# A change to a kernel

A Trainium2 kernel in raw Bass. Each change is traced through the code before it is run; then its result is given, and at the end why.

## The inputs

The reference program's inputs, by name, type and shape:

~~~text
x: float32 [4, 64, 400, 400]
L0_conv_w_center: float32 [2, 64]
L0_conv_w_step: float32 [2, 64]
L0_conv_w_prob: float32 [1, 64]
L1_conv_w_center: float32 [2, 64]
L1_conv_w_step: float32 [2, 64]
L1_conv_w_prob: float32 [1, 64]
~~~

## The kernel

This version passes the check below. Parts that the changes do not touch are left out, as marked.

~~~python
import numpy as np
import concourse.bass as bass
from concourse import mybir
from contextlib import ExitStack
F32 = mybir.dt.float32
F16 = mybir.dt.float16
BF16 = mybir.dt.bfloat16
I32 = mybir.dt.int32
ALU = mybir.AluOpType
ACT = mybir.ActivationFunctionType
AX = mybir.AxisListType
N, C, H, W = 4, 64, 400, 400
HW = H * W
PX = 128
CH2 = 2 * C
STRIP = 100
STRIPS = W // STRIP
BLK = 50
BROWS = H // BLK
BPX = BROWS * W
NB = 2 * BLK
TILES = BLK
COLS = BPX // PX
NEARBY = [8, 8, 4, 4]
BLANKS = 6
HELD = 4
HALF = BROWS // 2
CGROUPS = BROWS // HALF
QUAD = 32
TURNED = [(j, min(4, COLS - j)) for j in range(0, COLS, 4)]
PIECES = [(0, 2), (2, 4), (4, 7)]
LATECOLS = 100
STAGE = 16
KEYRUN = 50
KEYS = HW // PX
KRUNS = KEYS // KEYRUN
REACH = [1, 5]
RMAX = REACH[-1]
SIDES = [2 * r + 1 for r in REACH]
MAGIC = 8389632.0
TBLK = 4
TROWS = H // TBLK
SLOTS = 128
TURNS = SLOTS // 8
OWN = 1 << 27
BASE = 1 << 29
OWNED = float(np.array([BASE | OWN], np.int32).view(np.float32)[0])
GROUP = 4
DEPTH = 16
AHEAD = 4
COPYROWS = 16
NPE = 1 + 4 + 2 * STRIPS + 1 + 1
def grid_lines():
    s = np.arange(H, dtype=np.float32)
    g = np.float32(2) * s / np.float32(H - 1) - np.float32(1)
    x = (g + np.float32(1)) * np.float32(0.5) * np.float32(H - 1)
    d = x - s
    fix = {int(y): int(y) + (1 if d[y] > 0 else -1) for y in np.nonzero(d)[0]}
    return fix, {y: abs(d[y]) for y in fix}
FIX, WEIGHT = grid_lines()
def column_runs():
    left, runs = set(FIX), []
    while left:
        best = (0, 0, 0, 0)
        for y in sorted(left):
            for step in range(1, 13):
                n = 1
                while y + n * step in left and FIX[y + n * step] - y - n * step == FIX[y] - y:
                    n += 1
                if n > best[2]:
                    best = (y, step, n, FIX[y] - y)
        runs.append(best)
        left -= {best[0] + k * best[1] for k in range(best[2])}
    return runs
RUNS = column_runs()
NFIX = len(FIX)
INNER = [[y for y in sorted(FIX) if y // BROWS == t == FIX[y] // BROWS] for t in range(TILES)]
EARLY = {y // BROWS: y for y in FIX if FIX[y] // BROWS < y // BROWS}
LATE = {FIX[y] // BROWS: y for y in FIX if FIX[y] // BROWS > y // BROWS}
GROUPS = len(TURNED) * TILES + len(LATE)
# ... lines 81 to 102 left out
BATCHES = [[batches(t, most) for t in range(TILES)] for most in NEARBY]
WEIGHED = [[len(b[t]) if INNER[t] or t in LATE or t + 1 in LATE or t + 1 in EARLY else 0 for t in range(TILES)] for b in BATCHES]
BLENDED = [[len(b[t]) if INNER[t] or t in EARLY else 0 for t in range(TILES)] for b in BATCHES]
def turned_before(u, t):
    return u * GROUPS + len(TURNED) * t + sum(k < t for k in LATE)
def counted(marks, u, t):
    return sum(map(sum, marks[:u])) + sum(marks[u][:t])
def constants():
# ... lines 111 to 121 left out
    weights = np.array([WEIGHT[y + j * step] for y, step, n, _ in RUNS for j in range(n)], np.float32)
    halves = np.zeros((HALF, 6, HALF, 128), np.float32)
    for r in range(HALF):
        halves[r, :3, r, :C] = 1
        halves[r, 3:, r, C:] = 1
    halves = halves.reshape(6 * HALF, HALF * 128)
    return {
        "c_ident": np.eye(128, dtype=np.float32),
        "c_grid": blk,
        "c_halves": halves,
        "c_where": np.ascontiguousarray(where),
        "c_cols": np.ascontiguousarray(cols),
# ... lines 134 to 136 left out
def build(nc, x, weights, const, out):
    ctx = ExitStack()
    with ctx:
        def sb(name, shape, dt=F32):
            return ctx.enter_context(nc.sbuf_tensor(name, shape, dt))
        def sem(name):
            return ctx.enter_context(nc.semaphore(name))
        def dram(name, shape, dt=F32):
            return nc.dram_tensor(name, shape, dt, kind="Internal").ap()
# ... lines 146 to 149 left out
        convs = [dram(f"conv{i}", (10, HW)) for i in range(4)]
        gates = [dram(f"gate{i}", (H, 6, W), BF16) for i in range(4)]
        codemap = dram("codemap", (2, H + 2 * BROWS, W), F16)
        farmap = dram("farmap", (2, HW))
        farsrc = dram("farsrc", (2, HW))
        srcmap = dram("srcmap", (2, HW))
        moved = dram("moved", ((KEYS + 7) // 8, 128, STAGE * C))
        ident = sb("ident", [128, 128])
        minus = sb("minus", [128, 128])
        ident16 = sb("ident16", [128, 128], BF16)
        halves = sb("halves", [QUAD + 6 * HALF, HALF * 128], BF16)[QUAD:, :]
        grid = sb("grid", [128, BROWS + W + 2 + STAGE])
        iota32 = grid[:, BROWS:BROWS + W]
        w_conv = [sb(f"w_conv{l}", [128, QUAD]) for l in range(2)]
        half = sb("half", [128, 1])
# ... lines 165 to 171 left out
        INDEX, ARENA = 22244, 48724
        arena = sb("arena", [128, ARENA])
        used = [INDEX]
        def again(at, size, parts=128, dt=F32, first=0):
            words = size if dt in (F32, I32) else (size + 1) // 2
            a = arena[first:first + parts, at:at + words]
            return a if dt == F32 else a.bitcast(dt)
        def part(size, parts=128, dt=F32):
            a = again(used[0], size, parts, dt)
            used[0] += size if dt in (F32, I32) else (size + 1) // 2
            assert used[0] <= ARENA, used[0]
            return a
        def rows_part(at):
            return again(at, STRIPS * HALF * CH2, STRIP).rearrange("p (q r c) -> p q r c", r=HALF, c=CH2)
# ... lines 186 to 196 left out
        used[0] += W
        gate = [part(W) for _ in range(2)]
        sweep_at = used[0]
        T_WORDS = max(TURNED[b - 1][0] + TURNED[b - 1][1] - TURNED[a][0] for a, b in PIECES) * CH2
# ... lines 201 to 203 left out
        t_out += [again(rows_at[0] + BROWS * NFIX + a * T_WORDS, T_WORDS) for a in range(2)]
        htmp += [again(conv_at - (a + 1) * W, W) for a in range(2)] + gate
        assert BROWS * NFIX + 2 * T_WORDS + 2 * W <= 2 * STRIPS * HALF * CH2
        wtmp.append(again(rows_at[0], BROWS * NFIX).rearrange("p (r n) -> p r n", n=NFIX))
# ... lines 208 to 216 left out
        s_rows = [rows_part(a) for a in rows_at]
        gates_in = [again(a, W, 6 * HALF, BF16, QUAD) for a in gates_at]
        used[0] = 0
        c0m, c1m, s0m, s1m = (part(BPX, NB) for _ in range(4))
# ... lines 221 to 249 left out
        ps = ctx.enter_context(nc.psum_tensor("ps", [128, 8, 512], F32))
# ... lines 251 to 259 left out
        s_sxp = sem("s_sxp")
        s_gate = sem("s_gate")
        s_gcopy = sem("s_gcopy")
        s_mix = sem("s_mix")
        s_y = sem("s_y")
        s_wsub = [sem(f"s_wsub{k}") for k in range(2)]
# ... lines 266 to 273 left out
        s_kept = sem("s_kept")
        s_own = {e: sem(f"s_own_{e}") for e in ("sp", "pool", "dve")}
        def alone(eng, name):
            eng.sem_inc(s_own[name], 1)
        X = [x.rearrange("n c p -> (n c) p"), y1.rearrange("n c p -> (n c) p"), out.rearrange("n c p -> (n c) p")]
        with nc.Block() as block:
            @block.sync
            def _(sp):
                sp.dma_start(ident[:, :], const["c_ident"]).then_inc(s_const, 16)
                sp.dma_start(grid[:, :], const["c_grid"]).then_inc(s_const, 16)
                sp.dma_start(halves32, const["c_halves"]).then_inc(s_const, 16)
                sp.dma_start(lweight[:, :], const["c_weight"]).then_inc(s_const, 16)
                with nc.allow_non_contiguous_dma(reason="1280 weights"):
                    for l in range(2):
                        for i in range(2):
                            for kind in range(3):
                                for o in range(2 if kind < 2 else 1):
                                    sp.dma_start(w_conv[l][i * C:(i + 1) * C, 5 * i + 2 * kind + o:5 * i + 2 * kind + o + 1],
                                                 weights[3 * l + kind][o:o + 1, :].rearrange("o c -> c o")).then_inc(s_const, 16)
                sp.wait_ge(s_init, 1)
                for i in range(2):
                    for r in (0, H + RMAX):
                        sp.dma_start(codemap[i, r:r + RMAX, :], zrow).then_inc(s_const, 16)
                sp.wait_ge(s_const, 16 * 28)
            @block.vector
            def _(dve):
                nc.vector.memset(half[:, :], -0.5)
                nc.vector.memset(one[:, :], 1.0)
                nc.vector.memset(zrow, 0.0).then_inc(s_init, 1)
                dve.wait_ge(s_const, 16 * 28)
                for l in range(2):
                    for i in range(2):
                        nc.vector.memset(w_conv[l][(1 - i) * C:(2 - i) * C, 5 * i:5 * i + 5], 0.0)
                    nc.vector.memset(w_conv[l][:, 10:], 0.0)
                nc.vector.tensor_copy(halves, halves32)
                nc.vector.tensor_copy(ident16[:, :], ident[:, :])
                nc.vector.tensor_scalar(minus[:, :], ident[:, :], -1.0, None, ALU.mult).then_inc(s_init, 1)
                dve.wait_ge(s_init, 2)
        s_maps = sem("s_maps")
# ... lines 313 to 332 left out
        s_gld = [sem(f"s_gate_ld{a}") for a in range(3)]
# ... lines 334 to 336 left out
        def indices(u, cuts):
# ... lines 338 to 354 left out
            OFFSETS = SIDE * SIDE
            j0 = sum(SIDES[a // 2] ** 2 * (BROWS // 2) for a in range(u))
            STEPS = 2 * 2 + 15 + 16 * 2 + 1 + 4
            MSTEPS = 31 if sparse else 32
            PAST = 2 * HW if sparse else 4 * HW
            T = tables[u]
# ... lines 361 to 363 left out
            def m3(t):
                return t.rearrange("p (r w) -> p r w", w=W)
            def each(t):
                return [t[i * BLK:(i + 1) * BLK, :] for i in range(2)]
            def after(eng, clock, name):
                while clock[0] <= born[name]:
                    yield
                eng.wait_ge(s_v, mark[name])
            def blanks(count):
                for _ in range(count):
                    yield
            def vector(dve, clock):
                n = [steps["v"]]
                V = nc.vector
                def note(ins, name=None):
                    ins.then_inc(s_v, 1)
                    n[0] += 1
                    if name:
                        mark[name], born[name] = n[0], clock[0]
                def step(ins, name=None):
                    note(ins, name)
                    dve.wait_ge(s_v, n[0])
                def piece(ins, name=None):
                    note(ins, name)
                    yield
                    dve.wait_ge(s_v, n[0])
                def pieces(op, name=None):
                    for a in range(cuts):
                        size = BROWS // cuts
                        note(op(slice(a * size * W, (a + 1) * size * W), slice(a * size, (a + 1) * size)), name)
                        yield
                        dve.wait_ge(s_v, n[0])
# ... lines 396 to 403 left out
                yield from pieces(lambda c, r: V.tensor_copy(parts[2][:, c], z[:, c]), "gate")
# ... lines 405 to 488 left out
                def divide(link, row, col, number):
                    link(V.tensor_scalar(row, number, 0.5, 1.0 / W, ALU.add, ALU.mult))
                    link(V.tensor_scalar(row, row, 0.5, MAGIC, ALU.subtract, ALU.subtract))
                    link(V.tensor_scalar(row, row, MAGIC, None, ALU.add))
                    link(V.scalar_tensor_tensor(col, row, -float(W), number, ALU.mult, ALU.add))
# ... lines 494 to 497 left out
                with dve.Fori(0, rounds) as o:
                    k = [0]
                    def link(ins):
                        ins.then_inc(s_oct, 1)
                        k[0] += 1
                        dve.wait_ge(s_oct, o * STEPS + k[0])
                        if k[0] < 4:
                            alone(dve, "dve")
# ... lines 506 to 522 left out
                    assert k[0] == STEPS, k[0]
                    def one_hot(g):
                        h = hot[g % 2]
                        V.tensor_scalar(h[0], iota, row[:, g:g + 1], None, ALU.is_equal)
                        V.tensor_scalar(h[1], iota, row[:, g:g + 1], 1024.0, ALU.is_equal, ALU.mult)
                        V.tensor_scalar(h[2], iota, col[:, g:g + 1], lo[:, g:g + 1], ALU.is_equal, ALU.mult)
                        V.tensor_scalar(h[3], iota, col[:, g:g + 1], hi[:, g:g + 1], ALU.is_equal, ALU.mult).then_inc(s_hot, 1)
                    one_hot(0)
                    for g in range(16):
# ... lines 532 to 535 left out
                        for h in range(TBLK // 2) if g % 2 else ():
                            i, two = g // 2 * (TBLK // 2) + h, slice(2 * h, 2 * h + 2)
                            dve.wait_ge(s_put, o * (16 * TBLK) + g * TBLK + 2 * h + 2)
                            if i >= 2:
                                dve.wait_ge(s_max, o * (4 * TBLK) + i - 1)
                            V.tensor_tensor(far[:, g // 8, two], far[:, g // 8, two], ps[0:TROWS, two, 0:W], ALU.max).then_inc(s_max, 1)
                    dve.wait_ge(s_max, o * (4 * TBLK) + 4 * TBLK)
                step(V.memset(cnt, 0.0), "fartable")
# ... lines 544 to 629 left out
                    def link(ins):
                        ins.then_inc(s_lst2, 1)
                        k[0] += 1
                        dve.wait_ge(s_lst2, o * MSTEPS + k[0])
                        if k[0] < 4:
                            alone(dve, "dve")
# ... lines 636 to 653 left out
            def scalar(act, clock):
                cv = convs[u].rearrange("(i m) (b e) -> i m b e", i=2, b=BLK)
                for i in range(2):
                    act.dma_start(each(z)[i], cv[i, 4]).then_inc(s_zld, 16)
                act.dma_start(iota, const["c_iota"]).then_inc(s_maps, 16)
                yield
                for i in range(2):
                    for m, t in enumerate((c0m, c1m, s0m, s1m)):
                        act.dma_start(each(t)[i], cv[i, m]).then_inc(s_maps, 16)
                yield
                act.wait_ge(s_zld, (u + 1) * 32)
                nc.scalar.activation(z, z, ACT.Sigmoid).then_inc(s_zact, 1)
                yield
                act.wait_ge(s_zact, 2 * u + 1)
                nc.scalar.activation(z, z, ACT.Square, bias=half[0:NB, 0:1]).then_inc(s_zact, 1)
                yield from after(act, clock, "gate")
                for i in range(2):
                    for j, t in enumerate((near, *hit)):
                        act.dma_start(gates[u][:, 3 * i + j, :].rearrange("(b r) w -> b r w", r=BROWS),
                                      m3(each(t.bitcast(BF16))[i])).then_inc(s_gatest, 16)
                yield from after(act, clock, "code")
                for i in range(2):
                    act.dma_start(codemap[i, RMAX:RMAX + H, :].rearrange("(b r) w -> b (r w)", r=BROWS),
                                  each(code)[i]).then_inc(s_codest, 16)
                yield from after(act, clock, "halo")
                yield from blanks(8)
                act.wait_ge(s_codest, (u + 1) * 16 * 2)
                for i in range(2):
                    for m in range(3):
                        rows = min(BROWS, BROWS + 2 * RMAX - m * BROWS)
                        act.dma_start(halo[i * BLK:(i + 1) * BLK, m * BROWS:m * BROWS + rows, RMAX:RMAX + W],
                                      codemap[i, m * BROWS:m * BROWS + H, :].rearrange("(b r) w -> b r w", r=BROWS)[:, 0:rows]
                                      ).then_inc(s_halo, 16)
                yield
                for i in range(2):
                    act.dma_start(farmap[i].rearrange("(b e) -> b e", b=BLK), each(s1m)[i]).then_inc(s_farst, 16)
                yield from blanks(8)
                act.wait_ge(s_farst, u * 16 * 4 + 16 * 2)
                def keymaps(m):
                    act.dma_start(where, const["c_where"]).then_inc(s_keys, 16)
                    for i in range(2):
                        act.dma_start(key[:, i, :].rearrange("p (k e) -> p k e", e=KEYRUN),
                                      m[i].rearrange("(k p e) -> p k e", p=128, e=KEYRUN)).then_inc(s_keys, 16)
                keymaps(farmap)
                yield from after(act, clock, "fartable")
                for i in range(2):
                    act.dma_start(farsrc[i].rearrange("(b t w) -> t b w", b=TBLK, w=W), far[:, i]).then_inc(s_farst, 16)
                if not sparse:
                    act.dma_start(cols32, const["c_cols"]).then_inc(s_cols, 16)
                yield from blanks(7)
                act.wait_ge(s_farst, (u + 1) * 16 * 4)
                for i in range(2):
                    act.dma_start(each(s1m)[i], farsrc[i].rearrange("(b e) -> b e", b=BLK)).then_inc(s_farld, 16)
                yield from after(act, clock, "src")
                for i in range(2):
                    act.dma_start(srcmap[i].rearrange("(b e) -> b e", b=BLK), each(c0m if sparse else c1m)[i]).then_inc(s_srcst, 16)
                yield from blanks(7)
                act.wait_ge(s_srcst, (u + 1) * 16 * 2)
                keymaps(srcmap)
            def tensor(pe, clock):
                for a in range(BROWS // 2):
                    if a:
# ... lines 716 to 725 left out
                yield from after(pe, clock, "cmax0")
                nc.tensor.transpose(ps[0:1, 0, 0:128], small[:, 12, 2:3], ident[:, :]).then_inc(s_pe, 1)
                if u < 3:
                    yield from after(pe, clock, "octs0")
# ... lines 730 to 738 left out
                with pe.Fori(0, rounds) as o:
                    for h in range(8):
                        if h == 0:
                            pe.wait_ge(s_oct, o * STEPS + mark["listed"])
                        if h >= 2:
                            pe.wait_ge(s_oct, o * STEPS + mark["listed"] + 4 * (h - 1))
                        for e in range(2):
                            g, at = 2 * h + e, e * PX
# ... lines 747 to 751 left out
                    for g in range(16):
                        pe.wait_ge(s_hot, o * 16 + g + 1)
                        h = hot[g % 2]
                        for b in range(TBLK):
# ... lines 756 to 758 left out
                            nc.tensor.matmul(acc, h[0][:, b * TROWS:(b + 1) * TROWS], h[2], start=g % 2 == 0, stop=False)
                            nc.tensor.matmul(acc, h[1][:, b * TROWS:(b + 1) * TROWS], h[3], start=False, stop=g % 2 == 1).then_inc(s_put, 1)
                    pe.wait_ge(s_max, o * (4 * TBLK) + 4 * TBLK)
                if not sparse:
                    yield from after(pe, clock, "list")
                    for a in range(12):
                        if a >= 2:
                            yield from after(pe, clock, f"fill{a - 2}")
                        for j in range(HALF):
                            to = slice(j * NB, (j + 1) * NB)
                            if a < 4:
                                at = (a % 2 * HALF + j) * SLOTS
                                last = nc.tensor.transpose(ps[:, a % 2, to], (lsrc, lpos)[a // 2][:, at:at + SLOTS], ident[0:NB, 0:NB])
                            else:
                                at = (a % 2 * HALF + j) * W + (a - 4) // 2 * STRIP
                                last = nc.tensor.transpose(ps[0:STRIP, a % 2, to], c0m[:, at:at + STRIP], ident[0:NB, 0:NB])
                        last.then_inc(s_pe, 1)
                    yield from after(pe, clock, "fill10")
                    nc.tensor.matmul(ps[:, 0, 0:NB], flag[0:NB, 0:1].to_broadcast([NB, 128]), ident[0:NB, 0:NB],
                                     start=True, stop=True).then_inc(s_pe, 1)
                yield from after(pe, clock, "cmax1")
                nc.tensor.transpose(ps[0:1, 0, 0:128], small[:, 12, 2:3], ident[:, :]).then_inc(s_pe, 1)
            def gpsimd(pool, clock):
                rows = T.rearrange("h w (i c) -> (h w i) c", i=2)
# ... lines 783 to 806 left out
                with pool.Fori(0, rounds) as o:
# ... lines 808 to 817 left out
                    alone(pool, "pool")
            return vector, scalar, tensor, gpsimd, born
        def sweep(k, u_mix, u_tab, u_idx, pace=1.0, spell=0, shift=0, follows=None, begun=(0, 0)):
            mixing, tabling = u_mix is not None, u_tab is not None
            listed = mixing and u_mix >= 2
            behind = 1 if mixing else 0
            ROUNDS = TILES + (2 if tabling else 1)
            FR = 4 if tabling else 3
            RR = 3 if listed else 2
            GB = 2 if listed else 1
            SB = 4 if listed else 2
            CB = 1 if mixing else 2
            WB = 1 if mixing else 2
            BLENDAT = 2 if mixing else 3
            TR, CR = 2 if mixing else 4, len(c_out)
            def slot(t):
                return (t + shift) % FR
            f0, r0, y0, t0 = (list(counts[name]) for name in ("f", "rows", "y", "t"))
            for t in range(TILES):
                counts["f"][slot(t)] += 1
                counts["y"][slot(t)] += int(mixing)
            for n in range(2 * TILES):
                counts["rows"][n % RR] += int(mixing)
            for n in range(TILES * len(PIECES)):
                counts["t"][n % TR] += int(tabling)
            if u_idx is not None:
                vector, scalar, tensor, gpsimd, born = indices(u_idx, 2 if mixing else 1)
            else:
                vector = scalar = tensor = gpsimd = lambda eng, clock: iter(())
                born = {}
            owner = {}
            if mixing:
                lm, rm = u_mix // 2, slice(u_mix % 2 * CH2, u_mix % 2 * CH2 + CH2)
                rows = tables[u_mix].rearrange("h w (i c) -> (h w i) c", i=2)
                dense = tables[u_mix].rearrange("(q p) h c -> p q h c", p=STRIP)
                if listed:
                    dense = doubles[u_mix].rearrange("s (q p) h c -> p (s q) h c", p=STRIP)
                    gidx, gcol, keep = lists[u_mix]
            if tabling:
                lt = u_tab // 2
                flat = tables[u_tab].rearrange("h w c -> (h w) c").rearrange("(g p k) c -> g p (k c)", p=PX, k=COLS)
            source = X[u_mix // 2 if mixing else 0]
            rs = slice((u_mix if mixing else u_tab) % 2 * CH2, (u_mix if mixing else u_tab) % 2 * CH2 + CH2)
            def here(t):
                return 0 <= t < TILES
            def tile(t):
                return f[slot(t)]
            def loaded(eng, t):
                eng.wait_ge(s_fld[slot(t)], (f0[slot(t)] + t // FR + 1) * 16)
            def px(t):
                return slice(t * BPX, (t + 1) * BPX)
            def lifted(r):
                return listed and u_idx is None and r % 2 == 1
            def sums(r):
                return (4, 5, 2, 3)[r % SB]
            def turns_at(r):
                return {4: [0], 5: [1, 2], 6: [3, 4], 7: [5, 6]}.get(r, [])
            def owned(t):
                if u_idx is None and not mixing:
                    return "pool" if t % 2 else "dve"
                now = (t + behind) * BROWS + BLENDAT
                if u_idx == 0 and t % 3 == 0:
                    return "dve"
                return "dve" if "moved" in born and now <= born["moved"] + BROWS * spell else "pool"
            def blended(eng, t):
                n = u_tab * TILES + t
                eng.wait_ge(s_wb[n % 2], n // 2 + 1)
            def blend_columns(eng, E, t, part=len(RUNS)):
                n = u_tab * TILES + t
                cols = tile(t).rearrange("p (r w) -> p r w", w=W)
                tmp = wtmp[t % WB]
# ... lines 889 to 914 left out
            with nc.Block() as block:
                @block.vector
                def _(dve):
                    V = nc.vector
                    def one_hot(m):
                        V.tensor_scalar(oneh[m % 2][:, 0, :], iota32, gcol[:, 2 * m:2 * m + 1], None,
                                        ALU.is_equal).then_inc(s_onehot, 1)
                    def hide(m):
                        t, r, j = m // BROWS, m % BROWS, m // HALF
                        if m % HALF == 0:
                            dve.wait_ge(s_rld[j % RR], (r0[j % RR] + j // RR + 1) * 16)
                        s = s_rows[j % RR][:, :, m % HALF, :].rearrange("p q (e c) -> p q e c", e=2)
                        h = keep[:, t, :].rearrange("p (q r e) -> p q r e", r=BROWS, e=2)[:, :, r, :]
                        V.tensor_tensor(s, s, h.unsqueeze(3).to_broadcast([STRIP, STRIPS, 2, C]), ALU.mult).then_inc(s_kept, 1)
                    def mix(t, r):
                        done = (u_mix * TILES + t) * BROWS + r + 1
                        m = t * BROWS + r
                        if listed:
                            if m == 0:
                                for a in range(AHEAD):
                                    hide(a)
                                if u_idx is None:
                                    one_hot(0)
                            if u_idx is None and m + 1 < H:
                                one_hot(m + 1)
                            if m + AHEAD < H:
                                hide(m + AHEAD)
                        d, g, y = ps[:, sums(r), 0:W], gate[r % 2], tile(t)[:, r * W:(r + 1) * W]
                        if r == 0:
                            loaded(dve, t)
                        dve.wait_ge(s_sxp, done)
                        dve.wait_ge(s_gcopy, done)
                        if lifted(r):
                            V.tensor_tensor(d, d, y, ALU.subtract).then_inc(s_less, 1)
                            less[0] += 1
                            dve.wait_ge(s_less, less[0])
                        V.tensor_tensor(d, d, g, ALU.mult).then_inc(s_mix, 1)
                        dve.wait_ge(s_mix, done)
                        V.tensor_tensor(y, y, d, ALU.add).then_inc(s_y, 1)
                    def blend_rows(t, b):
# ... lines 955 to 990 left out
                    for t in range(ROUNDS):
                        for r in range(BROWS):
                            now = clock[0] = t * BROWS + r
                            if mixing and here(t):
                                mix(t, r)
                            if r == BLENDAT and tabling and here(t - behind):
                                owner[t - behind] = owned(t - behind)
                                if owner[t - behind] == "dve":
                                    part = 10 if mixing else len(RUNS)
                                    columns = blend_columns(dve, V, t - behind, part)
                            next(columns, None)
                            if not mixing:
                                for _ in columns:
                                    pass
                            if r in (2, 3) and mixing and tabling and here(t - 2):
                                for b in ((0,) if r == 2 else (1, 2)):
                                    blend_rows(t - 2, b)
                            if r == 3 and not mixing and here(t - 1):
                                for b in range(3):
                                    blend_rows(t - 1, b)
                            for _ in range(int((now + 1) * pace) - int(now * pace)):
                                next(work, None)
                    for _ in work:
                        clock[0] += 1
                @block.sync
                def _(sp):
                    def load_rows(u, j, ring, strips):
                        whole = tables[u].rearrange("(q p) h c -> p q h c", p=STRIP)
                        if u >= 2:
                            whole = doubles[u].rearrange("s (q p) h c -> p (s q) h c", p=STRIP)
                        sp.dma_start(s_rows[j % ring], whole[:, strips, j * HALF:(j + 1) * HALF, :]).then_inc(s_rld[j % ring], 16)
                        sp.dma_start(gates_in[j % ring], gates[u][j * HALF:(j + 1) * HALF].rearrange("r k w -> (r k) w")).then_inc(s_gld[j % ring], 16)
                    def strips_of(u):
                        if u < 2:
                            return slice(0, STRIPS)
                        return bass.ds(sp.value_load(flagis[u % 2][0:1, 0:1], min_val=0, max_val=STRIPS), STRIPS)
                    def left(t):
                        if tabling:
                            sp.wait_ge(s_xpose, turned_before(u_tab, t) + len(TURNED))
                        else:
                            sp.wait_ge(s_yst[slot(t)], (y0[slot(t)] + t // FR + 1) * 32)
                        alone(sp, "sp")
                    strips = strips_of(u_mix) if mixing else None
                    for t in range(TILES):
                        if t >= begun[0]:
                            if t >= FR:
                                left(t - FR)
                            sp.dma_start(tile(t), source[rs, px(t)]).then_inc(s_fld[slot(t)], 16)
                        for j in (2 * t, 2 * t + 1) if mixing else ():
                            if j < begun[1]:
                                continue
                            if j >= RR:
                                sp.wait_ge(s_sxp, u_mix * H + HALF * (j - RR + 1))
                                alone(sp, "sp")
                            load_rows(u_mix, j, RR, strips)
                    if follows:
                        mixed, tabled_next, ring, place = follows
                        half = (mixed if mixed is not None else tabled_next) % 2 * CH2
                        origin = X[mixed // 2 if mixed is not None else 0][half:half + CH2, :]
                        def next_tile(t):
                            left(max(n for n in range(TILES) if slot(n) == (t + place) % ring))
                            sp.dma_start(f[(t + place) % ring], origin[:, px(t)]).then_inc(s_fld[(t + place) % ring], 16)
                        next_tile(0)
                        if mixing:
                            sp.wait_ge(s_sxp, (u_mix + 1) * H)
                            sp.wait_ge(s_path, u_idx)
                            alone(sp, "sp")
                            ahead = strips_of(mixed)
                            for j in range(2):
                                load_rows(mixed, j, 3 if mixed >= 2 else 2, ahead)
                        next_tile(1)
                @block.gpsimd
                def _(pool):
                    clock = [0]
                    work = gpsimd(pool, clock)
                    if tabling:
                        for t in range(TILES):
                            if owner[t] == "pool":
                                for _ in blend_columns(pool, nc.gpsimd, t):
                                    pass
                            clock[0] = (t + behind + 1) * BROWS + BLENDAT
                            next(work, None)
                    if listed:
                        for g in range(H // GROUP):
                            if g >= DEPTH // GROUP:
                                pool.wait_ge(s_sxp, u_mix * H + GROUP * (g + 1) - DEPTH)
                                alone(pool, "pool")
                            for m in range(GROUP * g, GROUP * (g + 1)):
                                for e in range(2):
                                    pool.indirect_dma_start(
                                        got[:, m % DEPTH, e * C:(e + 1) * C], None, rows,
                                        bass.IndirectOffsetOnAxis(ap=gidx[:, 2 * m + e:2 * m + e + 1], axis=0)
                                        ).then_inc(s_gath[g % (DEPTH // GROUP)], 16)
                            clock[0] = GROUP * g + GROUP - 1
                            next(work, None)
                    clock[0] = 10 ** 9
                    for _ in work:
                        pass
                    if u_idx:
                        pool.sem_inc(s_path, 1)
                @block.tensor
                def _(pe):
                    def row(t, r):
                        n = u_mix * TILES + t
                        m, R = t * BROWS + r, n * BROWS + r
                        j = m // HALF
                        if m % HALF == 0:
                            pe.wait_ge(s_gld[j % RR], (r0[j % RR] + j // RR + 1) * 16)
                        if m >= GB:
                            pe.wait_ge(s_gcopy, R - GB + 1)
                        nc.tensor.matmul(ps[:, 6 + r % GB, 0:W], halves[:, m % HALF * 128:(m % HALF + 1) * 128], gates_in[j % RR],
                                         start=True, stop=True).then_inc(s_gate, 1)
                        rowed[0] = R + 1
                        if m >= SB:
                            pe.wait_ge(s_y, R - SB + 1)
                        if r == 0:
                            loaded(pe, t)
                        if not lifted(r):
                            nc.tensor.matmul(ps[:, sums(r), 0:W], minus[:, :], tile(t)[:, r * W:(r + 1) * W], start=True, stop=False)
                        if tabling and m % HALF == 1 and m > HALF:
                            conv(*divmod(m // HALF - 1, CGROUPS))
                        if listed:
                            pe.wait_ge(s_kept, (u_mix - 2) * H + m + 1)
                        elif m % HALF == 0:
                            pe.wait_ge(s_rld[j % RR], (r0[j % RR] + j // RR + 1) * 16)
                        for q in range(STRIPS):
                            last = nc.tensor.matmul(ps[:, sums(r), q * STRIP:(q + 1) * STRIP], s_rows[j % RR][:, q, m % HALF, :],
                                                    ident[0:STRIP, 0:STRIP], is_transpose=True, start=lifted(r) and q == 0, stop=not listed and q == STRIPS - 1)
                        if listed:
                            if m % GROUP == 0:
                                g = (u_mix - 2) * (H // GROUP) + m // GROUP
                                pe.wait_ge(s_gath[g % (DEPTH // GROUP)], (g // (DEPTH // GROUP) + 1) * (16 * 2 * GROUP))
                            pe.wait_ge(s_onehot, (u_mix - 2) * H + m + 1)
                            pe.wait_ge(s_onehot1, (u_mix - 2) * H + m + 1)
                            for e in range(2):
                                last = nc.tensor.matmul(ps[e * C:(e + 1) * C, sums(r), 0:W], got[:, m % DEPTH, e * C:(e + 1) * C],
                                                        oneh[m % 2][:, e, :], start=False, stop=True)
                        last.then_inc(s_sxp, 1)
                    def conv(t, h):
                        n = u_tab * TILES + t
                        count = n * CGROUPS + h
                        if mixing:
                            pe.wait_ge(s_y, (u_mix * TILES + t) * BROWS + (h + 1) * HALF)
                        elif h == 0:
                            loaded(pe, t)
                        if t * CGROUPS + h >= CB:
                            pe.wait_ge(s_cevac, count - CB + 1)
                        for j in range(HALF):
                            at = (h * HALF + j) * W
                            last = nc.tensor.matmul(ps[j * QUAD:(j + 1) * QUAD, 7 - count % CB, 0:W], w_conv[lt][:, :], tile(t)[:, at:at + W],
                                                    start=True, stop=True)
                        last.then_inc(s_conv, 1)
                    def turn(t, g):
                        count, (j0, size) = turned_before(u_tab, t) + g, TURNED[g]
                        if g == 0:
                            blended(pe, t)
                            if BLENDED[u_tab][t]:
                                pe.wait_ge(s_hb, counted(BLENDED, u_tab, t + 1))
                        if count - u_tab * GROUPS >= 2:
                            pe.wait_ge(s_tevac, count - 1)
                        pixels = tile(t).rearrange("p (q k) -> p k q", k=COLS)
                        for j in range(size):
                            last = nc.tensor.transpose(ps[:, 2 + count % 2, j * PX:(j + 1) * PX], pixels[:, j0 + j, :], ident[:, :])
                        last.then_inc(s_xpose, 1)
                        tabled[0] = count + 1
                    def turn_late(t):
                        count = turned_before(u_tab, t) + len(TURNED)
                        pe.wait_ge(s_late, u_tab * len(LATE) + sum(a < t for a in LATE) + 1)
                        pe.wait_ge(s_tevac, count - 1)
                        for j in range(W // LATECOLS):
                            last = nc.tensor.transpose(ps[0:LATECOLS, 2 + count % 2, j * CH2:(j + 1) * CH2],
                                                       patch[:, j * LATECOLS:(j + 1) * LATECOLS], ident[:, :])
                        last.then_inc(s_xpose, 1)
                        tabled[0] = count + 1
                    clock = [0]
                    work = tensor(pe, clock)
                    for t in range(ROUNDS):
                        for r in range(BROWS):
                            clock[0] = t * BROWS + r
                            if mixing and here(t):
                                row(t, r)
                            elif mixing and tabling and t == TILES and r == 1:
                                conv(TILES - 1, CGROUPS - 1)
                            elif not mixing and r < CGROUPS and here(t):
                                conv(t, r)
                            if tabling and here(t - 2):
                                for g in turns_at(r):
                                    turn(t - 2, g)
                            if r == BROWS - 1 and tabling and here(t - 2) and t - 2 in LATE:
                                turn_late(t - 2)
                            next(work, None)
# ... lines 1182 to 1185 left out
                def _(act):
                    def store_y(t, h):
                        n, at = u_mix * TILES + t, slice(h * BPX // 2, (h + 1) * BPX // 2)
                        act.wait_ge(s_y, n * BROWS + (h + 1) * HALF)
                        act.dma_start(X[lm + 1][rm, t * BPX + at.start:t * BPX + at.stop], tile(t)[:, at]).then_inc(s_yst[slot(t)], 16)
                    def evacuate_conv(t, h):
                        n = u_tab * TILES + t
                        count, to = n * CGROUPS + h, c_out[n % CR]
                        if h == 0 and n >= CR:
                            act.wait_ge(s_cst[n % CR], n // CR * (16 * HALF))
                        act.wait_ge(s_conv, count + 1)
                        nc.scalar.activation(to[:, h * W:(h + 1) * W], ps[:, 7 - count % CB, 0:W], ACT.Copy).then_inc(s_cevac, 1)
                        if h == CGROUPS - 1:
                            act.wait_ge(s_cevac, count + 1)
                            into = convs[u_tab][:, px(t)].rearrange("k (h j w) -> j k h w", h=CGROUPS, j=HALF)
                            for j in range(HALF):
                                act.dma_start(into[j], to[j * QUAD:j * QUAD + 10, :].rearrange("k (h w) -> k h w", h=CGROUPS)).then_inc(s_cst[n % CR], 16)
                    def evacuate(t, g):
                        n = u_tab * TILES + t
                        count, (j0, size) = turned_before(u_tab, t) + g, TURNED[g]
                        q = [g < b for _, b in PIECES].index(True)
                        a, b = PIECES[q]
                        nth, at = t * len(PIECES) + q, TURNED[a][0]
                        if g == a and nth >= TR:
                            act.wait_ge(s_tst[nth % TR], (t0[nth % TR] + nth // TR) * 16)
                        act.wait_ge(s_xpose, count + 1)
                        nc.scalar.activation(t_out[nth % TR][:, (j0 - at) * CH2:(j0 - at + size) * CH2], ps[:, 2 + count % 2, 0:size * PX],
                                             ACT.Copy).then_inc(s_tevac, 1)
                        if g == b - 1:
                            act.wait_ge(s_tevac, count + 1)
                            act.dma_start(flat[t][:, at * CH2:(j0 + size) * CH2],
                                          t_out[nth % TR][:, 0:(j0 + size - at) * CH2]).then_inc(s_tst[nth % TR], 16)
                    def evacuate_late(t):
                        n, count = u_tab * TILES + t, turned_before(u_tab, t) + len(TURNED)
                        nth = u_tab * len(LATE) + sum(a < t for a in LATE)
                        if nth:
                            act.wait_ge(s_lst, nth * 16)
                        act.wait_ge(s_xpose, count + 1)
                        nc.scalar.activation(late_out, ps[0:LATECOLS, 2 + count % 2, :], ACT.Copy).then_inc(s_tevac, 1)
                        act.wait_ge(s_tevac, count + 1)
                        for a in range(TR):
                            act.wait_ge(s_tst[a], (t0[a] + (t * len(PIECES) - 1 - a) // TR + 1) * 16)
                        act.dma_start(tables[u_tab][LATE[t]].rearrange("(q p) c -> p q c", p=LATECOLS),
                                      late_out.rearrange("p (q c) -> p q c", c=CH2)).then_inc(s_lst, 16)
                    def spread_gate(t, r):
                        R = (u_mix * TILES + t) * BROWS + r
                        if t * BROWS + r >= 2:
                            act.wait_ge(s_mix, R - 1)
                        act.wait_ge(s_gate, R + 1)
                        nc.scalar.activation(gate[r % 2], ps[:, 6 + r % GB, 0:W], ACT.Copy).then_inc(s_gcopy, 1)
                    def one_hot(m):
                        images = (1,) if u_idx is None else (0, 1)
                        done = 2 * H * (u_mix - 2) + m * len(images)
                        if m >= 2:
                            act.wait_ge(s_sxp, u_mix * H + m - 1)
                        for e in images:
                            to = oneh[m % 2][:, e, :]
                            last = nc.scalar.activation(to, iota32, ACT.Abs, bias=gcol[:, 2 * m + e:2 * m + e + 1])
                            last.then_inc(s_far_off, 1)
                        for a, e in enumerate(images):
                            to = oneh[m % 2][:, e, :]
                            act.wait_ge(s_far_off, done + a + 1)
                            last = nc.scalar.activation(to, to, ACT.Relu, bias=one[:, 0:1], scale=-1.0)
                            last.then_inc(s_onehot if e == 0 else s_onehot1, 1)
                    clock = [0]
                    work = scalar(act, clock)
                    if listed:
                        one_hot(0)
                    for t in range(ROUNDS):
                        for r in range(BROWS):
                            clock[0] = t * BROWS + r
                            if mixing and r == 0 and here(t - 1):
                                store_y(t - 1, 1)
                            if mixing and r == HALF and here(t):
                                store_y(t, 0)
                            if mixing and here(t):
                                spread_gate(t, r)
                                if listed and t * BROWS + r + 1 < H:
                                    one_hot(t * BROWS + r + 1)
                            m = t * BROWS + r
                            if mixing and tabling and m % HALF == 1 and HALF < m < H + 2:
                                evacuate_conv(*divmod(m // HALF - 1, CGROUPS))
                            elif not mixing and r < CGROUPS and here(t):
                                evacuate_conv(t, r)
                            if tabling and here(t - 2):
                                for g in turns_at(r):
                                    evacuate(t - 2, g)
                            if r == BROWS - 1 and tabling and here(t - 2) and t - 2 in LATE:
                                evacuate_late(t - 2)
                            next(work, None)
                    clock[0] = 10 ** 9
                    for _ in work:
                        pass
                    if tabling:
                        for a in range(CR):
                            act.wait_ge(s_cst[a], (((u_tab + 1) * TILES - 1 - a) // CR + 1) * (16 * HALF))
                        for a in range(TR):
                            act.wait_ge(s_tst[a], counts["t"][a] * 16)
                        act.wait_ge(s_lst, (u_tab + 1) * len(LATE) * 16)
                    if mixing:
                        for a in range(FR):
                            act.wait_ge(s_yst[a], counts["y"][a] * 32)
        sweep(0, None, 0, None, follows=(None, 1, 4, 2))
        sweep(1, None, 1, 0, pace=0.5, spell=99, shift=2, follows=(0, 2, 4, 0), begun=(2, 0))
        sweep(2, 0, 2, 1, spell=11, follows=(1, 3, 4, 2), begun=(2, 0))
        sweep(3, 1, 3, 2, pace=1.15, spell=3, shift=2, follows=(2, None, 3, 0), begun=(2, 2))
        sweep(4, 2, None, 3, pace=1.15, follows=(3, None, 3, 2), begun=(2, 2))
        sweep(5, 3, None, None, shift=2, begun=(2, 2))
_WEIGHTS = [f"L{l}_conv_w_{k}" for l in range(2) for k in ("center", "step", "prob")]
def kernel(**inputs):
# ... lines 1296 to 1302 left out
    given = {n: nc.dram_tensor(n, a.shape, mybir.dt.from_np(a.dtype), kind="ExternalInput").ap()
             for n, a in arrays.items()}
    out = nc.dram_tensor("out", (N, C, HW), F32, kind="ExternalOutput").ap()
# ... lines 1306 to 1309 left out
~~~

## The check

Each version is built for the chip and then run in the instruction-level simulator with its race detector on. The run must end, and the outputs must be finite and agree with the reference within bounds. A version can fail by a data race, a semaphore race, a deadlock, NaN or inf, wrong values, a read of memory that it has not written, or a refusal by the build. The simulator fills memory that was never written with NaN and refuses most reads of bytes that still belong to an earlier tile.

## Change 1, to the kernel above

~~~diff
--- before.py
+++ after.py
@@ -49,6 +49,7 @@
 DEPTH = 16
 AHEAD = 4
 COPYROWS = 16
+KEEPWARM = 200
 NPE = 1 + 4 + 2 * STRIPS + 1 + 1
 def grid_lines():
     s = np.arange(H, dtype=np.float32)
@@ -1018,8 +1019,8 @@
                         whole = tables[u].rearrange("(q p) h c -> p q h c", p=STRIP)
                         if u >= 2:
                             whole = doubles[u].rearrange("s (q p) h c -> p (s q) h c", p=STRIP)
+                        sp.dma_start(gates_in[j % ring], gates[u][j * HALF:(j + 1) * HALF].rearrange("r k w -> (r k) w")).then_inc(s_gld[j % ring], 16)
                         sp.dma_start(s_rows[j % ring], whole[:, strips, j * HALF:(j + 1) * HALF, :]).then_inc(s_rld[j % ring], 16)
-                        sp.dma_start(gates_in[j % ring], gates[u][j * HALF:(j + 1) * HALF].rearrange("r k w -> (r k) w")).then_inc(s_gld[j % ring], 16)
                     def strips_of(u):
                         if u < 2:
                             return slice(0, STRIPS)
@@ -1090,16 +1091,21 @@
                         pool.sem_inc(s_path, 1)
                 @block.tensor
                 def _(pe):
+                    def spread(m):
+                        j = m // HALF
+                        if m % HALF == 0:
+                            pe.wait_ge(s_gld[j % RR], (r0[j % RR] + j // RR + 1) * 16)
+                        if m >= GB:
+                            pe.wait_ge(s_gcopy, u_mix * H + m - GB + 1)
+                        nc.tensor.matmul(ps[:, 6 + m % GB, 0:KEEPWARM], minus[:, :], iota32[:, 0:KEEPWARM], start=True, stop=True)
+                        nc.tensor.matmul(ps[:, 6 + m % GB, 0:W], halves[:, m % HALF * 128:(m % HALF + 1) * 128], gates_in[j % RR],
+                                         start=True, stop=True).then_inc(s_gate, 1)
                     def row(t, r):
                         n = u_mix * TILES + t
                         m, R = t * BROWS + r, n * BROWS + r
                         j = m // HALF
-                        if m % HALF == 0:
-                            pe.wait_ge(s_gld[j % RR], (r0[j % RR] + j // RR + 1) * 16)
-                        if m >= GB:
-                            pe.wait_ge(s_gcopy, R - GB + 1)
-                        nc.tensor.matmul(ps[:, 6 + r % GB, 0:W], halves[:, m % HALF * 128:(m % HALF + 1) * 128], gates_in[j % RR],
-                                         start=True, stop=True).then_inc(s_gate, 1)
+                        if m == 0:
+                            spread(m)
                         rowed[0] = R + 1
                         if m >= SB:
                             pe.wait_ge(s_y, R - SB + 1)
@@ -1107,6 +1113,8 @@
                             loaded(pe, t)
                         if not lifted(r):
                             nc.tensor.matmul(ps[:, sums(r), 0:W], minus[:, :], tile(t)[:, r * W:(r + 1) * W], start=True, stop=False)
+                        if m + 1 < H:
+                            spread(m + 1)
                         if tabling and m % HALF == 1 and m > HALF:
                             conv(*divmod(m // HALF - 1, CGROUPS))
                         if listed:
@@ -1227,12 +1235,11 @@
                             act.wait_ge(s_tst[a], (t0[a] + (t * len(PIECES) - 1 - a) // TR + 1) * 16)
                         act.dma_start(tables[u_tab][LATE[t]].rearrange("(q p) c -> p q c", p=LATECOLS),
                                       late_out.rearrange("p (q c) -> p q c", c=CH2)).then_inc(s_lst, 16)
-                    def spread_gate(t, r):
-                        R = (u_mix * TILES + t) * BROWS + r
-                        if t * BROWS + r >= 2:
-                            act.wait_ge(s_mix, R - 1)
-                        act.wait_ge(s_gate, R + 1)
-                        nc.scalar.activation(gate[r % 2], ps[:, 6 + r % GB, 0:W], ACT.Copy).then_inc(s_gcopy, 1)
+                    def spread_gate(m):
+                        if m >= 2:
+                            act.wait_ge(s_mix, u_mix * H + m - 1)
+                        act.wait_ge(s_gate, u_mix * H + m + 1)
+                        nc.scalar.activation(gate[m % 2], ps[:, 6 + m % GB, 0:W], ACT.Copy).then_inc(s_gcopy, 1)
                     def one_hot(m):
                         images = (1,) if u_idx is None else (0, 1)
                         done = 2 * H * (u_mix - 2) + m * len(images)
@@ -1251,17 +1258,19 @@
                     work = scalar(act, clock)
                     if listed:
                         one_hot(0)
+                    if mixing:
+                        spread_gate(0)
                     for t in range(ROUNDS):
                         for r in range(BROWS):
                             clock[0] = t * BROWS + r
+                            if mixing and t * BROWS + r + 1 < H:
+                                if listed:
+                                    one_hot(t * BROWS + r + 1)
+                                spread_gate(t * BROWS + r + 1)
                             if mixing and r == 0 and here(t - 1):
                                 store_y(t - 1, 1)
                             if mixing and r == HALF and here(t):
                                 store_y(t, 0)
-                            if mixing and here(t):
-                                spread_gate(t, r)
-                                if listed and t * BROWS + r + 1 < H:
-                                    one_hot(t * BROWS + r + 1)
                             m = t * BROWS + r
                             if mixing and tabling and m % HALF == 1 and HALF < m < H + 2:
                                 evacuate_conv(*divmod(m // HALF - 1, CGROUPS))
~~~

### Trace

1. The diff, in order.
 - `KEEPWARM = 200`: a new column count.
 - `load_rows`: the `gates_in` DMA (`s_gld`) now precedes the `s_rows` DMA (`s_rld`).
 - Tensor: new `spread(m)` waits on `s_gld` and `s_gcopy`, adds a matmul of `minus` by `iota32[:, 0:200]` into bank `6 + m % GB`, then does the old gate matmul with `s_gate`.
 - `row`: calls `spread(0)` at m = 0 and `spread(m + 1)` after the minus matmul, ahead of `conv` and the transposes.
 - Scalar: `spread_gate(m)` is indexed by m. `spread_gate(0)` runs before the loop, and iteration m does `one_hot(m+1)`, then `spread_gate(m+1)`, ahead of `store_y`.

2. Indices. BROWS is 8, so `m % GB == r % GB` and `m % 2 == r % 2`. H = TILES*BROWS = 400, so `u_mix * H + m` equals the old R. Gate matmuls run at m = 0 and then 1..399, 400 per mixing sweep. Copies are `spread_gate(0)` plus m+1 < 400, also 400. `s_gate`, `s_gcopy` and `s_mix` each end a sweep at (u_mix+1)*400, which the next u's formulas expect.

3. Operands of the added matmul. `minus` is a [128,128] fp32 tensor written by the first block's vector code before `s_init` 2. `iota32` is `grid[:, BROWS:BROWS+W]`, loaded from `c_grid` under `s_const`, which both sync and vector await at 16*28 before that block ends. Columns 0:200 lie inside its 400. Neither is carved from `arena`. Output is 200 fp32, 800 bytes of one 2 KiB bank, on 128 partitions: legal for TensorE.

4. Does the dummy product leak into the gate? The next PE instruction writes 0:400 of the same bank with `start=True`. By the Trainium skill's PSUM page, such a matmul clears the bits and overwrites, and its TensorE page says matmuls start and complete in program order. Only the second increments `s_gate`, so ScalarE's read follows both. Closed on values.

5. Does the dummy write hit a bank still being read? Both matmuls sit behind the `s_gcopy` wait.
 - GB = 1: `spread(1)` waits for u*400+1, copy of row 0. `spread(200)` waits for +200, copies 0..199. `spread(399)` waits for +399.
 - GB = 2: `spread(2)` into bank 6 waits for +1, copy of row 0; `spread(3)` into bank 7 waits for +2, copy of row 1.
 
 At m = 0 the previous block has ended. Other bank users: sums use 4,5 or 4,5,2,3; turns use 2,3; the index work uses 0 to 3; conv with mixing has CB = 1 and uses 7. A clash on 7 needs listed together with tabling; the calls give u_mix=2 and 3 with u_tab None, so there is none.

6. The open accumulation group: minus matmul into `sums(r)` with `stop=False`, then `spread` in bank 6 or 7, then transposes into the sums bank. The zero region is one bank, so the sum's bits are untouched. `conv` already sits at the same point in bank 7.

7. `gates_in` lifetime. Block j overwrites slot j % RR after `s_sxp >= u*400 + 4*(j-RR+1)`. That count includes the last row of block j-RR. Each `spread(m)` is issued before row m's final transpose or matmul, and completion is in order, so the last reader is finished. The prefetch in `follows` waits for `(u_mix + 1) * H`, which covers `spread(399)`. For the first trip, `spread(0)` waits for the slot's count `r0+1`; later blocks use the same formula. Swapping the DMAs leaves each with its own semaphore and the same preceding waits, `s_path` included.

8. Can the earlier `s_gld` wait lock PE against SP? At m = 3 `spread(4)` needs block 1; RR = 2 issues it with no sxp wait. At m = 7 `spread(8)` needs block 2, whose wait is sxp 4, already issued; at m = 203 block 51 needs 200. SP must also pass `left(t-FR)` before block 2t. With tabling FR = 4, tile t-4 is turned during round t-2. Without it FR = 3, and `store_y(t-3, 1)` is issued at iteration (t-2)*8. Both precede m = 8t-1. Final: m = 395 needs block 99, sxp 392. Closed.

9. ScalarE against PE and VectorE.
 - Start: `spread_gate(0)` needs `spread(0)`, which waits only for its DMA. PE row 0 then waits for that copy (GB=1) and issues `spread(1)`; ScalarE iteration 0 copies row 1.
 - Middle: at iteration 200, `spread_gate(201)` needs mix of row 199 and `spread(201)`. The latter waits for copy 200, made at iteration 199. Mix 199 needs sxp of row 199 and copy 199. Row 199's transposes follow `spread(200)`, which waits for copy 199, made at iteration 198.
 - Conv: at m = 201 PE waits for y through row 199, needing mix 199, and for an evacuation four iterations back. ScalarE evacuates after `spread_gate(202)`, whose matmul precedes that conv on PE. No cycle.
 - Last: `spread_gate(399)` at iteration 398.

10. Gate buffers: `gate[m % 2]` is written after `s_mix >= u*400 + m - 1`, so mix m-2 has read the slot: the same value as before. VectorE still waits for `s_gcopy` of its own row.

11. Listed order. `one_hot(m+1)` waits for sxp count u*400+m, row m-1. That row needs `s_onehot1` from `one_hot(m-1)`, iteration m-2, and `spread(m)`, which waits for copy m-2. Both were issued. `s_kept` is four rows ahead. The `oneh` slot rule is unchanged.

12. Index work. ScalarE's step ending iteration a formerly required mix a-2; now mix a-1. Could VectorE work in iteration k wait on a ScalarE step two iterations later? Steps triggered by `after` run at born+1 or later, followed by 7 or 8 blanks. VectorE's matching waits are in left-out lines, so the slack cannot be counted. A cycle needs the wait to lead ScalarE's step by exactly two iterations. For PE, apart from the iterations that end in `turn_late`, the end of iteration p needed y p-2 (or mix p-3 through `one_hot` when listed) before; it now needs copy p or p-1, giving mix p-2 or p-3: no tightening there.

13. `store_y` after `spread_gate(m+1)`: its `s_y` wait concerns finished rows, and the matmul it now follows needs `loaded(pe, t)`, whose slot came from stores rounds earlier (step 8). `s_yst` counts are unchanged.

14. Weighing: no certain fault. The riskiest new access is the dummy write into bank 6 or 7, closed by `pe.wait_ge(s_gcopy, u_mix * H + m - GB + 1)` and the following `start=True` matmul. The residue is a possible deadlock through the unseen VectorE waits of step 12. The forecast is a pass.

Verdict before the run: it passes the check (chance of passing: 86 in 100).

### Result

The version passed the check. It also gave the right result on a Trainium2 chip.

## Why change 1 passed

A near version failed with a data race:

~~~text
PsumBankConflict: PSUM bank conflict (core 0): Activation READ(ps) and the earlier PE WRITE(ps) both use PSUM bank 6, partitions 0-31, and nothing orders them: the earlier instruction is PE instruction #3582 and engine Activation is only synchronized with PE instructions through #3575.
Prior Instruction I-22228 :  PE Matmult out=[dt.float32@ps_set+3472:[[4096, 128], [1, 112]]] in=[dt.float32@ident_set:[[128, 128], [1, 112]], dt.float32@minus_set:[[128, 128], [1, 128]]] start_tensor_calc=True stop_tensor_calc=True tile_size=(128, 128) tile_position=(0, 0) 
[cut]
~~~

From that version to this one (the hunks that bear on the fault; 3 others are left out):

~~~diff
--- before.py
+++ after.py
@@ -50,5 +50,5 @@
 AHEAD = 4
 COPYROWS = 16
-FILLS = 2
+KEEPWARM = 200
 NPE = 1 + 4 + 2 * STRIPS + 1 + 1
 def grid_lines():
@@ -1092,14 +1092,19 @@
                 @block.tensor
                 def _(pe):
+                    def spread(m):
+                        j = m // HALF
+                        if m % HALF == 0:
+                            pe.wait_ge(s_gld[j % RR], (r0[j % RR] + j // RR + 1) * 16)
+                        if m >= GB:
+                            pe.wait_ge(s_gcopy, u_mix * H + m - GB + 1)
+                        nc.tensor.matmul(ps[:, 6 + m % GB, 0:KEEPWARM], minus[:, :], iota32[:, 0:KEEPWARM], start=True, stop=True)
+                        nc.tensor.matmul(ps[:, 6 + m % GB, 0:W], halves[:, m % HALF * 128:(m % HALF + 1) * 128], gates_in[j % RR],
+                                         start=True, stop=True).then_inc(s_gate, 1)
                     def row(t, r):
                         n = u_mix * TILES + t
                         m, R = t * BROWS + r, n * BROWS + r
                         j = m // HALF
-                        if m % HALF == 0:
-                            pe.wait_ge(s_gld[j % RR], (r0[j % RR] + j // RR + 1) * 16)
-                        if m >= GB:
-                            pe.wait_ge(s_gcopy, R - GB + 1)
-                        nc.tensor.matmul(ps[:, 6 + r % GB, 0:W], halves[:, m % HALF * 128:(m % HALF + 1) * 128], gates_in[j % RR],
-                                         start=True, stop=True).then_inc(s_gate, 1)
+                        if m == 0:
+                            spread(m)
                         rowed[0] = R + 1
                         if m >= SB:
@@ -1128,6 +1135,4 @@
                                                         oneh[m % 2][:, e, :], start=False, stop=True)
                         last.then_inc(s_sxp, 1)
-                        for _ in range(FILLS):
-                            nc.tensor.matmul(ps[:, 6, W:], minus[:, :], ident[:, 0:512 - W], start=True, stop=True)
                     def conv(t, h):
                         n = u_tab * TILES + t
@@ -1231,10 +1236,9 @@
                         act.dma_start(tables[u_tab][LATE[t]].rearrange("(q p) c -> p q c", p=LATECOLS),
                                       late_out.rearrange("p (q c) -> p q c", c=CH2)).then_inc(s_lst, 16)
-                    def spread_gate(t, r):
-                        R = (u_mix * TILES + t) * BROWS + r
-                        if t * BROWS + r >= 2:
-                            act.wait_ge(s_mix, R - 1)
-                        act.wait_ge(s_gate, R + 1)
-                        nc.scalar.activation(gate[r % 2], ps[:, 6 + r % GB, 0:W], ACT.Copy).then_inc(s_gcopy, 1)
+                    def spread_gate(m):
+                        if m >= 2:
+                            act.wait_ge(s_mix, u_mix * H + m - 1)
+                        act.wait_ge(s_gate, u_mix * H + m + 1)
+                        nc.scalar.activation(gate[m % 2], ps[:, 6 + m % GB, 0:W], ACT.Copy).then_inc(s_gcopy, 1)
                     def one_hot(m):
                         images = (1,) if u_idx is None else (0, 1)
~~~

The riskiest new access is the dummy write `ps[:, 6 + m % GB, 0:KEEPWARM]`, into the bank that ScalarE reads for the gate. For m >= `GB`, `pe.wait_ge(s_gcopy, u_mix * H + m - GB + 1)` precedes it; for a smaller m, no copy of this sweep has yet read that bank, and the previous block has ended. With `GB` 1 all copies through row m-1 are done. With `GB` 2 copies through row m-2 are done, and row m-1 uses the other bank. The next copy waits on `s_gate`, which only the second matmul raises. Matmuls complete in program order (the Trainium skill's TensorE page), so the dummy write has ended too. `start=True` on the second matmul overwrites its product.

The near version issued its `FILLS` matmuls into `ps[:, 6, W:]` after `last.then_inc(s_sxp, 1)`. Neither an `s_gcopy` wait before them nor an `s_gate` increment after them ordered them with the copy of that row. The message names `ps_set+3472`, which is 6*512 + 400, with 112 columns: the fill. ScalarE was synchronized through PE #3575 and the write was #3582. #3575 is likely the gate matmul; the message does not name it.

Columns 400 to 511 are disjoint from the copy's 0 to 399, yet the bank conflicts. The Trainium skill's PSUM page and the message both give that rule: order accesses by bank and quadrant. The passing version removes those fills and puts the dummy write between the wait and the increment.

The trace in hindsight. The forecast was right. Steps 4 and 5 decided it: the `s_gcopy` wait ahead of the dummy write, and `s_gate` raised only by the matmul behind it. A statement in step 12 is false: steps triggered by `after` are "followed by 7 or 8 blanks". That holds after "halo" (8), "fartable" (7) and "src" (7). After "gate" the code goes to `after(act, clock, "code")` with no blanks, and after "code" to "halo" with none. Step 12 is also inexact where it says that ScalarE's step ending iteration a "formerly required mix a-2": at every fourth iteration `store_y` already waited for `s_y` of row a-1, which needs mix a-1. Step 12 also rested on left-out VectorE waits for its possible deadlock; the pass settles that doubt for this build and its schedule. The other sums recount correctly, including `s_sxp` 4, 200 and 392 in step 8.

To carry over. When a filler matmul is added to a PSUM bank that another engine reads, check that it follows the wait for the last read and precedes the matmul whose increment releases the next read; disjoint columns of the bank do not help.
